# Tensor-engine issue order in the phase-A handover between the two batch groups, and a small tidy-up of the statistics chain

A Trainium2 kernel in raw Bass, reviewed for correctness before it was run.

## The reference

~~~python
import numpy as np
import jax
import jax.numpy as jnp
def _softmax(x, axis=-1):
    return jax.nn.softmax(x, axis=axis)
def _gelu(x):
    return jax.nn.gelu(x, approximate=True)
def _silu(x):
    return jax.nn.silu(x)
def _sigmoid(x):
    return jax.nn.sigmoid(x)
def _layernorm(x, axis=-1, eps=1e-05):
    m = jnp.mean(x, axis=axis, keepdims=True)
    v = jnp.var(x, axis=axis, keepdims=True)
    return (x - m) / jnp.sqrt(v + eps)
def _scatter_add(tgt, idx, src, axis=0):
    return tgt.at[idx].add(src)
def _segment_sum(src, seg, n):
    return jax.ops.segment_sum(src, seg, n)
kernel_name = 'mk_conv_preact_d2_conv_nchw1024_r4_b82f04'
def setup_inputs(seed: int=0):
    np.random.seed(seed)
    _w = jnp.asarray
    def _rec_inputs():
        import jax
        import jax.numpy as jnp
        _gk = jax.random.key(seed)
        x = -7.109e-06 + 0.09999 * jax.random.normal(jax.random.fold_in(_gk, 1), (16, 256, 16, 16), jnp.float32)
        return x
    x = _rec_inputs()
    def _L0_conv_setup():
        import jax, jax.numpy as jnp
        import numpy as np
        B, N, Fh, T, K, C = (16, 256, 16, 16, 3, 16)
        def _col_softmax(S):
            return jax.nn.softmax(S, axis=1)
        key = jax.random.key(seed)
        ks = jax.random.split(key, 16)
        rn = lambda k, shape, s: jax.random.normal(k, shape, dtype=jnp.float32) * s
        x = rn(ks[0], (B, N, Fh, T), 0.1)
        cheb = rn(ks[1], (K, N, N), 1.0 / np.sqrt(N))
        Theta = rn(ks[2], (K, Fh, C), (2.0 / (Fh + C)) ** 0.5)
        W1 = rn(ks[3], (T,), T ** (-0.5))
        W2 = rn(ks[4], (Fh, T), (2.0 / (Fh + T)) ** 0.5)
        W3 = rn(ks[5], (Fh,), Fh ** (-0.5))
        b_s = jnp.zeros((1, N, N), jnp.float32)
        V_s = rn(ks[6], (N, N), N ** (-0.5))
        U1 = rn(ks[7], (N,), N ** (-0.5))
        U2 = rn(ks[8], (Fh, N), (2.0 / (Fh + N)) ** 0.5)
        U3 = rn(ks[9], (Fh,), Fh ** (-0.5))
        b_e = jnp.zeros((1, T, T), jnp.float32)
        V_e = rn(ks[10], (T, T), T ** (-0.5))
        tw = rn(ks[11], (C, C, 1, 3), (2.0 / (C * 3)) ** 0.5)
        tb = jnp.zeros((C,), jnp.float32)
        rw = rn(ks[12], (C, Fh), (2.0 / Fh) ** 0.5)
        rb = jnp.zeros((C,), jnp.float32)
        gamma = jnp.ones((C,), jnp.float32)
        beta = jnp.zeros((C,), jnp.float32)
        return dict(x=x, cheb=cheb, Theta=Theta, W1=W1, W2=W2, W3=W3, b_s=b_s, V_s=V_s, U1=U1, U2=U2, U3=U3, b_e=b_e, V_e=V_e, tw=tw, tb=tb, rw=rw, rb=rb, gamma=gamma, beta=beta)
    _L0_conv_all = _L0_conv_setup()
    _L0_conv_in = {k: v for k, v in _L0_conv_all.items() if k in ('cheb', 'Theta', 'W1', 'W2', 'W3', 'b_s', 'V_s', 'U1', 'U2', 'U3', 'b_e', 'V_e', 'tw', 'tb', 'rw', 'rb', 'gamma', 'beta')}
    del _L0_conv_all
    def _L1_conv_setup():
        import jax, jax.numpy as jnp
        import numpy as np
        B, C, H, W = (2, 256, 16, 16)
        E, TOP_K = (8, 2)
        FFN = C
        key = jax.random.key(seed)
        ks = jax.random.split(key, 5)
        s = 0.02
        return {'hidden_states': jax.random.normal(ks[0], (B, C, H, W), jnp.float32), 'gate_w': jax.random.normal(ks[1], (E, C), jnp.float32) * s, 'w1': jax.random.normal(ks[2], (E, FFN, C), jnp.float32) * s, 'w2': jax.random.normal(ks[3], (E, C, FFN), jnp.float32) * s, 'w3': jax.random.normal(ks[4], (E, FFN, C), jnp.float32) * s}
    _L1_conv_all = _L1_conv_setup()
    _L1_conv_in = {k: v for k, v in _L1_conv_all.items() if k in ('gate_w', 'w1', 'w2', 'w3')}
    del _L1_conv_all
    return {'x': x, 'L0_conv_cheb': _L0_conv_in['cheb'], 'L0_conv_Theta': _L0_conv_in['Theta'], 'L0_conv_W1': _L0_conv_in['W1'], 'L0_conv_W2': _L0_conv_in['W2'], 'L0_conv_W3': _L0_conv_in['W3'], 'L0_conv_b_s': _L0_conv_in['b_s'], 'L0_conv_V_s': _L0_conv_in['V_s'], 'L0_conv_U1': _L0_conv_in['U1'], 'L0_conv_U2': _L0_conv_in['U2'], 'L0_conv_U3': _L0_conv_in['U3'], 'L0_conv_b_e': _L0_conv_in['b_e'], 'L0_conv_V_e': _L0_conv_in['V_e'], 'L0_conv_tw': _L0_conv_in['tw'], 'L0_conv_tb': _L0_conv_in['tb'], 'L0_conv_rw': _L0_conv_in['rw'], 'L0_conv_rb': _L0_conv_in['rb'], 'L0_conv_gamma': _L0_conv_in['gamma'], 'L0_conv_beta': _L0_conv_in['beta'], 'L1_conv_gate_w': _L1_conv_in['gate_w'], 'L1_conv_w1': _L1_conv_in['w1'], 'L1_conv_w2': _L1_conv_in['w2'], 'L1_conv_w3': _L1_conv_in['w3']}
def reference(x, L0_conv_cheb, L0_conv_Theta, L0_conv_W1, L0_conv_W2, L0_conv_W3, L0_conv_b_s, L0_conv_V_s, L0_conv_U1, L0_conv_U2, L0_conv_U3, L0_conv_b_e, L0_conv_V_e, L0_conv_tw, L0_conv_tb, L0_conv_rw, L0_conv_rb, L0_conv_gamma, L0_conv_beta, L1_conv_gate_w, L1_conv_w1, L1_conv_w2, L1_conv_w3):
    import jax
    import jax.numpy as jnp
    def _L0_conv_ref(x, cheb, Theta, W1, W2, W3, b_s, V_s, U1, U2, U3, b_e, V_e, tw, tb, rw, rb, gamma, beta):
        import jax, jax.numpy as jnp
        import numpy as np
        B, N, Fh, T, K, C = (16, 256, 16, 16, 3, 16)
        def _col_softmax(S):
            return jax.nn.softmax(S, axis=1)
        lhs = jnp.einsum('bnft,n->btf', x, U1) @ U2
        rhs = jnp.einsum('f,bnft->bnt', U3, x)
        prod = jnp.einsum('btn,bns->bts', lhs, rhs)
        E = jnp.einsum('kj,bij->bik', V_e, jax.nn.sigmoid(prod + b_e))
        E = _col_softmax(E)
        x_tat = jnp.einsum('bnfj,bjt->bnft', x, E)
        lhs2 = jnp.einsum('bnft,t->bnf', x_tat, W1) @ W2
        rhs2 = jnp.einsum('f,bnft->btn', W3, x_tat)
        prod2 = jnp.einsum('bnt,btm->bnm', lhs2, rhs2)
        S = jnp.einsum('kj,bij->bik', V_s, jax.nn.sigmoid(prod2 + b_s))
        S = _col_softmax(S)
        out = jnp.zeros((B, N, C, T), x.dtype)
        for k in range(cheb.shape[0]):
            r = jnp.einsum('mn,bmn,bmft->bnft', cheb[k], S, x)
            out = out + jnp.einsum('bnft,fo->bnot', r, Theta[k])
        sg = jax.nn.relu(out)
        tc = jax.lax.conv_general_dilated(sg.transpose(0, 2, 1, 3), tw, (1, 1), ((0, 0), (1, 1)), dimension_numbers=('NCHW', 'OIHW', 'NCHW'))
        tc = (tc + tb[None, :, None, None]).transpose(0, 2, 1, 3)
        res = jnp.einsum('bnft,of->bnot', x, rw) + rb[None, None, :, None]
        y = jax.nn.relu(res + tc)
        mu = jnp.mean(y, axis=-1, keepdims=True)
        var = jnp.var(y, axis=-1, keepdims=True)
        return (y - mu) / jnp.sqrt(var + 1e-05) * gamma + beta
    def _L1_conv_ref(hidden_states, gate_w, w1, w2, w3):
        import jax, jax.numpy as jnp
        import numpy as np
        B, C, H, W = (2, 256, 16, 16)
        E, TOP_K = (8, 2)
        FFN = C
        b, c = (hidden_states.shape[0], hidden_states.shape[1])
        space = hidden_states.shape[2:]
        x = jnp.transpose(hidden_states, (0, 2, 3, 1)).reshape(-1, c)
        logits = x @ gate_w.T
        probs = jax.nn.softmax(logits.astype(jnp.float32), axis=-1)
        rw, sel = jax.lax.top_k(probs, TOP_K)
        rw = rw / jnp.sum(rw, axis=-1, keepdims=True)
        rw = rw.astype(x.dtype)
        combine = jnp.sum(jax.nn.one_hot(sel, E, dtype=x.dtype) * rw[..., None], axis=1)
        out = jnp.zeros_like(x)
        for e in range(E):
            h = jax.nn.gelu(x @ w1[e].T, approximate=False) * (x @ w3[e].T)
            out = out + combine[:, e:e + 1] * (h @ w2[e].T)
        out = out.reshape(b, *space, c)
        return jnp.transpose(out, (0, 3, 1, 2))
    def _gn(v, G=32, eps=1e-05):
        B_, C_, H_, W_ = v.shape
        g = v.reshape(B_, G, C_ // G, H_, W_)
        m = jnp.mean(g, axis=(2, 3, 4), keepdims=True)
        s = jnp.var(g, axis=(2, 3, 4), keepdims=True)
        return ((g - m) / jnp.sqrt(s + eps)).reshape(v.shape)
    def _ln_c(v, eps=1e-06):
        m = jnp.mean(v, axis=1, keepdims=True)
        s = jnp.var(v, axis=1, keepdims=True)
        return (v - m) / jnp.sqrt(s + eps)
    def _ln_t(v, eps=1e-05):
        m = jnp.mean(v, axis=-1, keepdims=True)
        s = jnp.var(v, axis=-1, keepdims=True)
        return (v - m) / jnp.sqrt(s + eps)
    def _to_tokens(v):
        B_, C_, H_, W_ = v.shape
        return v.reshape(B_, C_, H_ * W_).transpose(0, 2, 1)
    def _from_tokens(t, like):
        B_, C_, H_, W_ = like.shape
        return t.transpose(0, 2, 1).reshape(B_, C_, H_, W_)
    x = x + _L0_conv_ref(_gn(x), L0_conv_cheb, L0_conv_Theta, L0_conv_W1, L0_conv_W2, L0_conv_W3, L0_conv_b_s, L0_conv_V_s, L0_conv_U1, L0_conv_U2, L0_conv_U3, L0_conv_b_e, L0_conv_V_e, L0_conv_tw, L0_conv_tb, L0_conv_rw, L0_conv_rb, L0_conv_gamma, L0_conv_beta)
    x = x + _L1_conv_ref(_gn(x), L1_conv_gate_w, L1_conv_w1, L1_conv_w2, L1_conv_w3)
    return x
_drawn_inputs = setup_inputs
def setup_inputs(seed=0):
    import zlib
    import numpy as np
    out = dict(_drawn_inputs(seed))
    spreads = {'L0_conv_b_s': (0.0, 0.8),
     'L0_conv_b_e': (0.0, 0.8),
     'L0_conv_tb': (0.0, 0.1),
     'L0_conv_rb': (0.0, 0.1),
     'L0_conv_gamma': (1.0, 0.2),
     'L0_conv_beta': (0.0, 0.1)}
    factors = {'L0_conv_cheb': 8.0,
     'L0_conv_Theta': 8.0,
     'L0_conv_W1': 8.0,
     'L0_conv_W2': 8.0,
     'L0_conv_W3': 8.0,
     'L0_conv_V_s': 8.0,
     'L0_conv_U1': 8.0,
     'L0_conv_U2': 8.0,
     'L0_conv_U3': 8.0,
     'L0_conv_V_e': 8.0,
     'L0_conv_tw': 8.0,
     'L1_conv_gate_w': 4.551,
     'L1_conv_w1': 4.073,
     'L1_conv_w2': 3.937,
     'L1_conv_w3': 3.953}
    for name, (base, spread) in spreads.items():
        noise = np.random.default_rng([zlib.crc32(name.encode()), seed]).standard_normal(out[name].shape)
        drawn = base * np.exp(spread * noise) if base else spread * noise
        out[name] = jnp.asarray(drawn.astype(out[name].dtype))
    for name, factor in factors.items():
        out[name] = (out[name] * factor).astype(out[name].dtype)
    return out
~~~

## The kernel before

This version deadlocked:

~~~text
DeadlockException: Deadlock detected!
simulate(): machine quiescent with 33 timeline(s) still parked — deadlock:
  core 0 I-1787: parked on SemWait { wait: SyncWait { sync_type: semaphore, id: 120, ant_name: Some("a_tr"), wait_mode: sem_ge_imm, wait_value: Some(17), wait_reg: None }, receive_overhead_ns: 8 }
  core 0 I-1789: parked on DeviceAcquire { device: Engine { engine: Activation, component: WAIT_STAGE }, role: OTHER, parts: DeviceParts { mask: 65535, mode: 0 } }
  core 0 I-1791: parked on DeviceAcquire { device: Engine { engine: Activation, component: WAIT_STAGE }, role: OTHER, parts: DeviceParts { mask: 65535, mode: 0 } }
  core 0 I-1793: parked on DeviceAcquire { device: Engine { engine: Activation, component: WAIT_STAGE }, role: OTHER, parts: DeviceParts { mask: 65535, mode: 0 } }
  core 0 I-1795: parked on DeviceAcquire { device: Engine { engine: Activation, component: WAIT_STAGE }, role: OTHER, parts: DeviceParts { mask: 65535, mode: 0 } }
  core 0 I-2509: parked on SemWait { wait: SyncWait { sync_type: semaphore, id: 135, ant_name: Some("a_gh"), wait_mode: sem_ge_imm, wait_value: Some(2), wait_reg: None }, receive_overhead_ns: 8 }
  core 0 I-3085: parked on SemWait { wait: SyncWait { sync_type: semaphore, id: 134, ant_name: Some("a_rep"), wait_mode: sem_ge_imm, wait_value: Some(1), wait_reg: None }, receive_overhead_ns: 7 }
[cut]
~~~

Parts that the change does not touch are left out, as marked.

~~~python
from contextlib import ExitStack
import concourse.bass as bass
from concourse import mybir
F32 = mybir.dt.float32
I32 = mybir.dt.int32
BF16 = mybir.dt.bfloat16
ALU = mybir.AluOpType
ACT = mybir.ActivationFunctionType
AX = mybir.AxisListType.X
P = 128
B, N, F, T = 16, 256, 16, 16
C = N // P
FT = F * T
TH = P // F
H = FT // P
K = 3
BAND = (TH + 1) * F
GB = 8
GROUPS = B // GB
LOADS = 4
PAIRS = GB // 2
E = 8
TT = FT // P
TOKENS = B * FT
CAP = TOKENS + P
ROW = N + 2
TILES = 2 * TOKENS // P + E
EPS = 1e-5
BITS = E.bit_length() - 1
AHEAD = 6
START = 2
ID, TRI, ONE, GRP = 0, P, 2 * P, 3 * P
BLK = 4 * P
DSC = BLK + TH + 4
EBASE = DSC + E
TIDX = EBASE + E
PCOL = TIDX + TILES
REP = PCOL + 1
NCONST = REP + FT
SIZES = dict(theta=K * 16, rw=16, tw=3 * 16, w2=T, w3=1, tb=16, rb=16, gamma=T, beta=T,
             u3=F, uu=C * 48, gate=C * E, vet=T, bet=T, w1=1)
COL, NSMALL = {}, 0
# ... lines 43 to 45 left out
NV = C * 16 + C
MAGIC = 1597463007.0
def done(b):
    return b + (1 + START)
class Steps:
    def __init__(self, eng, sem, turn, per_turn):
        self.eng, self.sem, self.base, self.per, self.n = eng, sem, turn * per_turn, per_turn, 0
    def __call__(self, ins):
        ins.then_inc(self.sem, 1)
# ... lines 55 to 61 left out
    def close(self):
        assert self.n == self.per, (self.n, self.per)
def weave(*chains, along=()):
    chains = list(chains)
# ... lines 66 to 79 left out
def build(nc, x, consts, small, cheb, vst, bst, w13t, w2t, xrows, yrows, out):
    with ExitStack() as ctx:
        def sb(name, shape, dt=F32):
            return ctx.enter_context(nc.sbuf_tensor(name, [P] + shape, dt))
        def sem(name):
            return ctx.enter_context(nc.semaphore(name))
        bank = [ctx.enter_context(nc.psum_tensor(f"bank{i}", [P, 512], F32)) for i in range(8)]
# ... lines 87 to 110 left out
        A = work[:, zs:zs + As].rearrange("p (b c k n) -> p b c k n", b=2, c=C, k=K)
# ... lines 112 to 181 left out
        ld_c = sem("ld_c"); ld_w = sem("ld_w"); ld_m = sem("ld_m")
        ld_x = [sem(f"ld_x{i}") for i in range(LOADS)]
        wkp = sem("wkp"); consts_ready = sem("consts_ready"); zeros_ready = sem("zeros_ready")
        a_v = sem("a_v"); a_hv = sem("a_hv"); a_w = sem("a_w")
# ... lines 186 to 217 left out
        def _(sp):
            sp.dma_start(cst[:], consts).then_inc(ld_c, 16)
            sp.dma_start(sml[:], small).then_inc(ld_c, 16)
            n = B // LOADS
            for g in range(LOADS):
                sp.dma_start(xs[:, g * n:(g + 1) * n], x_v[:, g * n:(g + 1) * n]).then_inc(ld_x[g], 16)
            sp.dma_start(chebs[:], cheb).then_inc(ld_w, 16)
            sp.dma_start(vs[:], vst).then_inc(ld_w, 16)
            sp.dma_start(bs[:], bst).then_inc(ld_w, 16)
            for dst, src in ((w13, w13t), (w2, w2t)):
                sp.dma_start(dst[:], src).then_inc(ld_m, 16)
            sp.wait_ge(fill_ready, 1)
            sp.dma_start(xrows[E * CAP:E * CAP + P, :], fill[:]).then_inc(fill_done, 16)
            sp.wait_ge(fill_rows, 1)
            fill_behind(sp, range(E // 2))
            sp.wait_ge(tables, 1)
            sp.wait_ge(fill_done, 16 * (E + 1))
            for q in range(2):
                sp.wait_ge(sc_done[q], 16 * 2 * TT * (B // 2))
            def load_tile(t, q):
                r = sp.value_load(itab[0:1, 1, bass.ds(t, 1)], min_val=0, max_val=E * CAP)
                sp.dma_start(xt[:, q], xrows[bass.ds(r, P), :]).then_inc(c_ld[q], 16)
            load_tile(0, 0)
            load_tile(1, 1)
            with sp.Fori(0, TILES // 2 - 1) as i:
                for q in range(2):
                    sp.wait_ge(c_ld[q], 16 * (i + 1))
                    sp.sem_inc(c_in, 1)
                    sp.wait_ge(c_tr, 2 * i + (q + 1))
                    sp.wait_ge(c_de, 2 * i + (q + 1))
                    load_tile(2 * i + (q + 2), q)
            for q in range(2):
                sp.wait_ge(c_ld[q], 16 * (TILES // 2))
                sp.sem_inc(c_in, 1)
            for q in range(4):
                sp.wait_ge(c_st[q], 16 * (TILES // 4))
            def load_d(b, q):
                sp.dma_start(yy[:, q, 0], y_v[:, 0, b]).then_inc(d_ld[q], 16)
                sp.dma_start(yy[:, q, 1], y_v[:, 1, b]).then_inc(d_ld[q], 16)
            def landed(q, pairs):
                sp.wait_ge(d_ld[q], 32 * pairs)
                sp.sem_inc(d_in, 1)
            for q in range(4):
                load_d(q, q)
            landed(0, 1)
            landed(1, 1)
            with sp.Fori(0, B // 4 - 1) as i:
                for q in range(4):
                    landed((q + 2) % 4, i + (1 if q < 2 else 2))
                    sp.wait_ge(d_s, 4 * i + (q + 1 + START))
                    load_d(4 * i + (q + 4), q)
            landed(2, B // 4)
            landed(3, B // 4)
        @block.tensor
        def _(pe):
            mm = nc.tensor.matmul
            for n in "b_gh b_pr b_L b_tr b_z b_main b_conv b_g1 b_g2 b_tk b_gt b_lg b_pf".split():
                pe.sem_inc(s[n], START)
            for c in (a_tr, c_up, c_dn, c_ht):
                pe.sem_inc(c, START)
            pe.wait_ge(ld_c, 32)
            def norm_mean(g):
                pe.wait_ge(a_stat, g + 1)
                mm(bank[0][:, 0:GB * C], cs(GRP, P), mv[:, :, 0], start=True, stop=True).then_inc(a_mean, 1)
            def norm_var(g):
                pe.wait_ge(a_q, g + 1)
                mm(bank[0][:, 0:GB * C], cs(GRP, P), gd[:, 2], start=True, stop=True).then_inc(a_var, 1)
            def turn_x(g, j):
                pe.wait_ge(a_xnv, GB * g + (j + 1))
                pe.wait_ge(a_xna, GB * g + (j + 1))
                pe.wait_ge(a_xT, GB * g + (j + 1))
                for h in range(H):
                    for c in range(C):
                        last = nc.tensor.transpose(bank[1 + j % 2][:, (h * C + c) * P:(h * C + c + 1) * P],
                                                   xn[:, j, c, h * P:(h + 1) * P], ident)
                last.then_inc(a_tr, 1)
            def through_u(g, jj):
                u = PAIRS * g + jj
                if u >= 2:
                    pe.wait_ge(a_um, u - 1)
                for c in range(C):
                    last = mm(bank[3 + jj % 2][0:48, :], sm("uu")[:, c * 48:(c + 1) * 48], xn[:, 2 * jj:2 * jj + 2, c],
                              start=(c == 0), stop=(c == C - 1))
                last.then_inc(a_uq, 1)
            def pair(g, jj):
                turn_x(g, 2 * jj)
                turn_x(g, 2 * jj + 1)
                through_u(g, jj)
            def temporal_product(g):
                pe.wait_ge(a_ca, g + 1)
                pe.wait_ge(a_es, g)
                pe.nop(nofuse=True)
                for j in range(GB):
                    last = mm(bank[5][0:T, j * T:(j + 1) * T], ca[0:T, 0, j], ca[0:T, 1, j], start=True, stop=True)
                last.then_inc(a_pr, 1)
            def temporal_logits(g):
                pe.wait_ge(a_th, g + 1)
                pe.nop(nofuse=True)
                mm(bank[5][0:T, 0:GB * T], sml[0:T, COL["vet"]:COL["vet"] + T],
                   eb[0:T, 1].rearrange("p b t -> p (b t)"), start=True, stop=True).then_inc(a_er, 1)
            def turn_attention(g):
                pe.wait_ge(a_et, g + 1)
                pe.nop(nofuse=True)
                for j in range(GB):
                    last = mm(bank[6][0:T, j * (T + 1):(j + 1) * (T + 1)], eb[0:T, 0, j], i16w1[0:T, :],
                              start=True, stop=True)
                last.then_inc(a_ej, 1)
            def spread(g):
                pe.wait_ge(a_ec, g + 1)
                for h in range(H):
                    last = mm(bank[7][:, h * GB * (T + 1):(h + 1) * GB * (T + 1)],
                              cst[0:T, REP + h * P:REP + (h + 1) * P], ej[0:T].rearrange("p b t -> p (b t)"),
                              start=True, stop=True)
                last.then_inc(a_rep, 1)
            norm_mean(0)
            norm_var(0)
            for jj in range(PAIRS):
                pair(0, jj)
            norm_mean(1)
            norm_var(1)
            temporal_product(0)
            pair(1, 0)
            temporal_logits(0)
            pair(1, 1)
            turn_attention(0)
            pair(1, 2)
            spread(0)
            pair(1, 3)
            temporal_product(1)
            temporal_logits(1)
            turn_attention(1)
            spread(1)
            def mix(b, p):
                pe.wait_ge(s["b_lr"], done(b - 1))
                if not isinstance(b, int) or b >= 5:
                    pe.wait_ge(s["b_tkc"], done(b - 5))
                pe.wait_ge(s["b_gb"], done(b))
                for h in range(H):
                    last = mm(bank[0][0:48, 0:N], ghb[:, p, h], xT[:, b, h], start=(h == 0), stop=(h == H - 1))
                last.then_inc(s["b_gh"], 1)
            def product(b, p):
                pe.wait_ge(s["b_lr"], done(b))
                pe.wait_ge(s["b_exp"], done(b - 1))
                for c in range(C):
                    last = mm(bank[1][:, c * N:(c + 1) * N], lr[0:T, p, N + c * P:N + (c + 1) * P],
                              lr[0:T, p, 0:N], start=True, stop=True)
                last.then_inc(s["b_pr"], 1)
            def logits(b, p):
                pe.wait_ge(s["b_th"], done(b))
                for c in range(C):
                    for j in range(C):
                        last = mm(bank[1][:, c * N:(c + 1) * N], vs[:, j, c * P:(c + 1) * P], sg[:, p, j],
                                  start=(j == 0), stop=(j == C - 1))
                last.then_inc(s["b_L"], 1)
            def turn_softmax(b, p):
                pe.wait_ge(s["b_pn"], done(b))
                pe.wait_ge(s["b_A"], done(b - 1))
                if not isinstance(b, int) or b >= 4:
                    pe.wait_ge(s["b_sh"], done(b - 4))
                for m in range(C):
                    for n in range(C):
                        last = nc.tensor.transpose(bank[3][:, m * N + n * P:m * N + (n + 1) * P],
                                                   pn[:, n, m * P:(m + 1) * P], ident)
                last.then_inc(s["b_tr"], 1)
            def features(b, p, c):
                pe.wait_ge(s["b_xb"], done(b))
                for h in range(H):
                    pe.wait_ge(s["b_zc"], (b * 4 + (c * H + h)) + (START - 1))
                    mm(bank[4 + h][:, 0:K * P], xTb[:, p, h, c * P:(c + 1) * P],
                       thetabd[:].rearrange("p k t o -> p (k t o)"), start=True, stop=True).then_inc(s["b_z"], 1)
            def graph(b, p, h, c):
                if h == 0 and c == 0:
                    pe.wait_ge(s["b_A"], done(b))
                    pe.wait_ge(s["b_zc"], (b * 4 + 4) + START)
                    pe.wait_ge(s["b_relu"], done(b - 1))
                for k in range(K):
                    last = mm(bank[6][:, h * N:(h + 1) * N], z[:, p, c, k, h], A[:, p, c, k],
                              start=(c == 0 and k == 0), stop=(c == C - 1 and k == K - 1))
                if h == H - 1 and c == C - 1:
                    last.then_inc(s["b_main"], 1)
            def conv(b, p):
                pe.wait_ge(s["b_relu"], done(b))
                pe.wait_ge(s["b_y"], done(b - 1))
                for c in range(C):
                    o = bank[7][:, c * FT:(c + 1) * FT]
                    for h in range(H):
                        mm(o[:, h * P:(h + 1) * P], xTb[:, p, h, c * P:(c + 1) * P],
                           rwbd[:].rearrange("p t o -> p (t o)"), start=(c == 0 and h == 0), stop=False,
                           skip_group_check=True)
                    for h in range(H):
                        a = h * (FT - BAND)
                        last = mm(o[:, a:a + BAND], sgT[:, h, c * P:(c + 1) * P], convm[:, h],
                                  start=False, stop=(c == C - 1 and h == H - 1), skip_group_check=True)
                last.then_inc(s["b_conv"], 1)
            def gn_mean(b, p):
                pe.wait_ge(s["b_st"], done(b))
                pe.wait_ge(s["b_slot"], done(b - 2))
                mm(bank[2][:, 0:C], cs(GRP, P), mv2[:, :, 0], start=True, stop=True).then_inc(s["b_g1"], 1)
            def gn_var(b, p):
                pe.wait_ge(s["b_q"], done(b))
                mm(bank[2][:, 0:C], cs(GRP, P), gd2[:, 2], start=True, stop=True).then_inc(s["b_g2"], 1)
            def tokens(b, p):
                pe.wait_ge(s["b_xn"], done(b))
                pe.wait_ge(s["b_lr"], done(min(b + 4, B - 1) if isinstance(b, int) else b + 4))
                pe.wait_ge(s["b_A"], done(min(b + 3, B - 1) if isinstance(b, int) else b + 3))
                for c in range(C):
                    last = mm(bank[3][0:E, 0:FT], sm("gate")[:, c * E:(c + 1) * E], xn2[:, c], start=(c == 0),
                              stop=(c == C - 1))
                last.then_inc(s["b_gt"], 1)
                for k in range(TT):
                    for c in range(C):
                        last = nc.tensor.transpose(bank[0][:, k * N + c * P:k * N + (c + 1) * P],
                                                   xn2[:, c, k * P:(k + 1) * P], ident)
                last.then_inc(s["b_tk"], 1)
            def turn_logits(b, p):
                pe.wait_ge(s["b_gtc"], done(b))
                pe.nop(nofuse=True)
                for k in range(TT):
                    last = nc.tensor.transpose(bank[3][:, FT + k * E:FT + (k + 1) * E], lgT[0:E, k * P:(k + 1) * P],
                                               cst[0:E, ID:ID + E])
                last.then_inc(s["b_lg"], 1)
            def prefix(b, p):
                pe.wait_ge(s["b_nb"], done(min(b + 1, B - 1) if isinstance(b, int) else b + 1))
                pe.wait_ge(s["b_M"], done(b))
                mm(bank[2][:, 64:64 + E], tri[:], mb[:, 0], start=True, stop=True)
                mm(bank[2][:, 72:72 + E], tri[:], mb[:, 1], start=True, stop=False)
                mm(bank[2][:, 72:72 + E], one[:], mb[:, 0], start=False, stop=True)
                mm(bank[2][:, 80:80 + E], one[:], mb[:, 0], start=True, stop=False)
                mm(bank[2][:, 80:80 + E], one[:], mb[:, 1], start=False, stop=True).then_inc(s["b_pf"], 1)
            def turn(i, q, ahead2, ahead1, now, back1, back2, back3):
                if ahead1:
                    logits(i + 1, 1 - q)
                if now:
                    graph(i, q, 0, 0)
                    graph(i, q, 0, 1)
                if ahead2:
                    mix(i + 2, q)
                if back2:
                    gn_mean(i - 2, q)
                if now:
                    graph(i, q, 1, 0)
                if ahead1:
                    turn_softmax(i + 1, 1 - q)
                if back2:
                    gn_var(i - 2, q)
                if now:
                    graph(i, q, 1, 1)
                if ahead1:
                    features(i + 1, 1 - q, 0)
                if ahead2:
                    product(i + 2, q)
                if now:
                    conv(i, q)
# ... lines 471 to 479 left out
            pe.wait_ge(ld_w, 48)
            pe.wait_ge(a_gh, GROUPS)
            schedule(pe, turn)
            pe.wait_ge(ld_m, 32)
# ... lines 484 to 718 left out
        def _(pool):
# ... lines 720 to 722 left out
            nc.gpsimd.memset(gh[:], 0.0).then_inc(wkp, 1)
            nc.gpsimd.memset(cnt[:], 0.0).then_inc(wkp, 1)
            nc.gpsimd.memset(fill[:], 0.0).then_inc(wkp, 1)
            pool.wait_ge(ld_c, 32)
            pool.wait_ge(wkp, 3)
            nc.gpsimd.tensor_scalar(fill[:, N:N + 1], cs(PCOL, 1), float(TOKENS), None, ALU.add).then_inc(wkp, 1)
            nc.gpsimd.tensor_scalar(fill[:, N + 1:N + 2], cs(PCOL, 1), 0.0, -1.0, ALU.mult, ALU.add).then_inc(wkp, 1)
            for k in range(TT):
                ins = nc.gpsimd.tensor_scalar(tok[:, k:k + 1], cs(PCOL, 1), float(k * P), None, ALU.add)
                ins.then_inc(wkp, 1)
            pool.wait_ge(wkp, 5 + TT)
            pool.sem_inc(fill_ready, 1)
            pool.sem_inc(zeros_ready, 1)
            G = nc.gpsimd
            blk3 = lambda n: blk.rearrange("p (t u) -> p t u", u=1).to_broadcast([P, TH, n])
            over_t = lambda a: a.rearrange("p (u n) -> p u n", u=1).to_broadcast([P, TH, a.shape[1]])
            step = Steps(pool, wkp, 1, 5 + TT)
            step.per = H * 3 + K + 5
            for k in range(K):
                G.tensor_tensor(thetabd[:, k], over_t(sm("theta")[:, k * 16:(k + 1) * 16]), blk3(16), ALU.mult
                                ).then_inc(wkp, 1)
            G.tensor_tensor(rwbd[:], over_t(sm("rw")), blk3(16), ALU.mult).then_inc(wkp, 1)
            G.tensor_copy(tri[:], cs(TRI, P)).then_inc(wkp, 1)
            G.tensor_copy(one[:], cs(ONE, P)).then_inc(wkp, 1)
            step.n = K + 3
            step(G.tensor_tensor(negb[:], sm("tb"), sm("rb"), ALU.add))
            step(G.tensor_scalar(negb[:], negb[:], -1.0, None, ALU.mult))
            for h in range(H):
                def band(out_, dt):
                    q = BLK + dt + (1 - h)
                    on = cst[:, q:q + TH + 1].rearrange("p (t u) -> p t u", u=1).to_broadcast([P, TH + 1, 16])
                    w = sm("tw")[:, dt * 16:(dt + 1) * 16].rearrange("p (u n) -> p u n", u=1).to_broadcast([P, TH + 1, 16])
                    return G.tensor_tensor(out_.rearrange("p (t o) -> p t o", o=16), w, on, ALU.mult)
                band(convm[:, h], 0)
                band(convt[:, 0], 1)
                step(band(convt[:, 1], 2))
                step(G.tensor_tensor(convm[:, h], convm[:, h], convt[:, 0], ALU.add))
                step(G.tensor_tensor(convm[:, h], convm[:, h], convt[:, 1], ALU.add))
            step.close()
            pool.sem_inc(consts_ready, 1)
            def ln_out(b, p):
                pool.wait_ge(s["b_dn"], done(b))
                step = Steps(pool, p_x1, b, 2)
                over = lambda a: a.rearrange("p (u t) -> p u t", u=1).to_broadcast([P, C * 16, T])
                flat = lambda a: a.rearrange("p c (o t) -> p (c o) t", t=T)
                step(nc.gpsimd.tensor_tensor(flat(yg[:]), flat(y[:, p]), over(sm("gamma")), ALU.mult))
                step(nc.gpsimd.tensor_tensor(flat(yg[:]), flat(yg[:]), over(sm("beta")), ALU.add))
                step.close()
                nc.gpsimd.tensor_tensor(xs[:, b], xs[:, b], yg[:], ALU.add).then_inc(s["b_x1"], 1)
            def scatter(b, q):
                pool.wait_ge(s["b_slot"], done(b))
                pool.wait_ge(s["b_tkc"], done(b))
                pool.nop(nofuse=True)
                for w in range(2):
                    for k in range(TT):
                        pool.indirect_dma_start(
                            xrows, bass.IndirectOffsetOnAxis(ap=slot[:, q, w, k:k + 1], axis=0),
                            xtok[:, q, k], None).then_inc(sc_done[q], 16)
            def landed(q, b):
                pool.wait_ge(sc_done[q], (b + (2 - q)) * (16 * TT))
                pool.sem_inc(s["b_sc"], 1)
            def turn(i, q, ahead2, ahead1, now, back1, back2, back3):
                if not isinstance(i, int) or i >= 4:
                    landed(q, i - 4)
                if back1:
                    ln_out(i - 1, 1 - q)
                if back3:
                    scatter(i - 3, 1 - q)
            pool.wait_ge(a_gh, GROUPS)
            schedule(pool, turn)
            landed((B - 1) % 2, B - 1)
            pool.sem_inc(c_di, 4)
            def put_rows(t, q):
                pool.wait_ge(c_de, t + 1)
                pool.nop(nofuse=True)
                nc.gpsimd.tensor_copy(dest[:, q], dn[:, 1, q]).then_inc(c_di, 1)
                pool.wait_ge(c_y, t + (1 + START))
                pool.wait_ge(c_di, t + (1 + 4))
                pool.nop(nofuse=True)
                pool.indirect_dma_start(yrows, bass.IndirectOffsetOnAxis(ap=dest[:, q], axis=0),
                                        yo[:, q], None, bounds_check=2 * TOKENS - 1, oob_is_err=False
                                        ).then_inc(c_st[q], 16)
            for q in range(3):
                put_rows(q, q)
            with pool.Fori(0, TILES // 4 - 1) as i:
                for q in range(4):
                    put_rows(4 * i + (q + 3), (q + 3) % 4)
                    pool.wait_ge(c_st[q], 16 * (i + 1))
                    pool.sem_inc(c_out, 1)
            put_rows(TILES - 1, 3)
            for q in range(4):
                pool.wait_ge(c_st[q], 16 * (TILES // 4))
        @block.vector
        def _(dve):
            V = nc.vector
            for n in "b_gb b_bs b_max b_rec b_A b_y b_cen b_var b_dn b_st b_q b_nb b_sh b_M b_slot".split():
                dve.sem_inc(s[n], START)
            dve.wait_ge(ld_c, 32)
            V.tensor_copy(mk[0:32], sml[0:32, COL["u3"]:COL["u3"] + F])
            V.tensor_copy(mk[32:48], cst[32:48, ID + 32:ID + 48])
            V.tensor_copy(i16w1[0:T, 0:T], cst[0:T, ID:ID + T])
            V.tensor_copy(i16w1[0:T, T:T + 1], sml[0:T, COL["w1"]:COL["w1"] + 1])
            def reciprocal_root(step, v, out_):
                bits, guess = v[:, 1].bitcast(I32), out_
                yield from step.then(V.tensor_scalar(bits, v[:, 0].bitcast(I32), 1, None, ALU.arith_shift_right))
                yield from step.then(V.tensor_scalar(guess.bitcast(I32), bits, -1.0, MAGIC, ALU.mult, ALU.add))
                for last in (False, False, True):
                    yield from step.then(V.tensor_tensor(v[:, 2], v[:, 0], guess, ALU.mult))
                    yield from step.then(V.scalar_tensor_tensor(out=v[:, 3], in0=v[:, 2], scalar=-0.5, in1=guess, op0=ALU.mult,
                                                op1=ALU.mult))
                    if last:
                        yield from step.then(V.scalar_tensor_tensor(out=v[:, 3], in0=v[:, 3], scalar=0.5, in1=guess, op0=ALU.add,
                                                    op1=ALU.mult))
                        yield from step.then(V.tensor_tensor(guess, guess, v[:, 3], ALU.add))
                    else:
                        yield from step.then(V.scalar_tensor_tensor(out=guess, in0=v[:, 3], scalar=1.5, in1=guess, op0=ALU.add,
                                                    op1=ALU.mult))
            def run(chain):
                for _ in chain:
                    pass
            GC = GB * C
            mask = mk[0:48].rearrange("p (u f) -> p u f", u=1).to_broadcast([48, 2 * T, F])
            wide = lambda a: a.rearrange("p (b u) -> p b u", u=1).to_broadcast([T, GB, T])
            def stats(g):
                step = Steps(dve, a_w, g, 1)
                per = GC * LOADS // GROUPS // 4
                for j in range(GC):
                    if j % 8 == 0:
                        dve.wait_ge(ld_x[(GC * g + j) // 8], 16)
                    ins = V.bn_stats(st6[:, j], xs[:, GB * g + j // C, j % C])
                    if j < GC - 1:
                        yield
                yield from step.then(ins)
                step.close()
                dve.nop(nofuse=True)
                for j in range(GC):
                    ins = V.bn_aggr(mv[:, j], st6[:, j])
                ins.then_inc(a_stat, 1)
                yield
            def norm(g):
                step = Steps(dve, a_hv, g, 16)
                dve.wait_ge(a_mean, g + 1)
                V.tensor_copy(gd[:, 1], bank[0][:, 0:GC])
                yield from step.then(V.tensor_tensor(gd[:, 0], mv[:, :, 0], bank[0][:, 0:GC], ALU.subtract))
                yield from step.then(V.tensor_tensor(gd[:, 0], gd[:, 0], gd[:, 0], ALU.mult))
                V.tensor_tensor(gd[:, 2], gd[:, 0], mv[:, :, 1], ALU.add).then_inc(a_q, 1)
                yield
                dve.wait_ge(a_var, g + 1)
                if g:
                    dve.wait_ge(a_xna, GB * g)
                yield from step.then(V.tensor_scalar(vq[:, 0, 0:GC], bank[0][:, 0:GC], EPS, None, ALU.add))
                yield from reciprocal_root(step, vq[:, :, 0:GC], gr[:, 0])
                yield from step.then(V.scalar_tensor_tensor(out=gr[:, 1], in0=gd[:, 1], scalar=-1.0, in1=gr[:, 0],
                                                            op0=ALU.mult, op1=ALU.mult))
                step.close()
                dve.sem_inc(a_nb, 1)
            def normalise_x(g):
                for j in range(GB):
                    if g:
                        dve.wait_ge(a_tr, GB * (g - 1) + (j + 1 + START))
                        dve.wait_ge(a_uq, PAIRS * (g - 1) + (j // 2 + 1))
                    V.tensor_scalar(xn[:, j, 0].rearrange("p (t f) -> p f t", f=F),
                                    xs[:, GB * g + j, 0].rearrange("p (f t) -> p f t", t=T),
                                    gr[:, 0, j * C:j * C + 1], gr[:, 1, j * C:j * C + 1], ALU.mult, ALU.add
                                    ).then_inc(a_xnv, 1)
                    yield
            def factors(g, step):
                flat = lambda a: a.rearrange("p b t -> p (b t)")
                half = GB // 2
                for jj in range(PAIRS):
                    dve.wait_ge(a_uq, PAIRS * g + (jj + 1))
                    V.tensor_tensor(uq[0:48, jj * 2 * T:(jj + 1) * 2 * T],
                                    bank[3 + jj % 2][0:48, :].rearrange("p (j f) -> p j f", f=F),
                                    mask, ALU.mult).then_inc(a_um, 1)
                    yield
                    if jj % 2 == 1:
                        w = jj // 2
                        dve.wait_ge(a_um, PAIRS * g + (jj + 1))
                        if g and w == 0:
                            dve.wait_ge(a_pr, g)
                        yield from step.then(V.tensor_reduce(flat(ca[0:48, 0, w * half:(w + 1) * half]),
                                                             uq[0:48, w * half * T:(w + 1) * half * T], AX, ALU.add))
                V.tensor_copy(flat(ca[0:T, 1]), flat(ca[32:32 + T, 0])).then_inc(a_ca, 1)
                yield
            def attend(g, step):
                dve.wait_ge(a_pr, g + 1)
                bet = sml[0:T, COL["bet"]:COL["bet"] + T].rearrange("p (u t) -> p u t", u=1).to_broadcast([T, GB, T])
                e5 = bank[5][0:T, 0:GB * T].rearrange("p (b t) -> p b t", b=GB)
                V.tensor_tensor(eb[0:T, 0], e5, bet, ALU.add).then_inc(a_pb, 1)
                yield
                dve.wait_ge(a_er, g + 1)
                yield from step.then(V.tensor_reduce(es[0:T, 0], e5, AX, ALU.max))
                V.tensor_tensor(eb[0:T, 0], e5, wide(es[0:T, 0]), ALU.subtract).then_inc(a_es, 1)
                yield
                dve.wait_ge(a_ex, g + 1)
                yield from step.then(V.tensor_reduce(es[0:T, 1], eb[0:T, 2], AX, ALU.add))
                yield from step.then(V.reciprocal(es[0:T, 2], es[0:T, 1]))
                V.tensor_tensor(eb[0:T, 0], eb[0:T, 2], wide(es[0:T, 2]), ALU.mult).then_inc(a_et, 1)
                yield
                dve.wait_ge(a_ej, g + 1)
                V.tensor_copy(ej[0:T].rearrange("p b t -> p (b t)"), bank[6][0:T, 0:GB * (T + 1)]).then_inc(a_ec, 1)
                yield
                dve.wait_ge(a_rep, g + 1)
                for h in range(H):
                    r7 = bank[7][:, h * GB * (T + 1):(h + 1) * GB * (T + 1)].rearrange("p (b t) -> p b t", b=GB)
                    gg = gh[:, GB * g:GB * (g + 1), h]
                    yield from step.then(V.tensor_copy(es[:, 3], r7[:, :, T]))
                    V.tensor_tensor(gg[:, :, 0:T], sm("w2").rearrange("p (u t) -> p u t", u=1).to_broadcast([P, GB, T]),
                                    es[:, 3].rearrange("p (b u) -> p b u", u=1).to_broadcast([P, GB, T]), ALU.mult)
                    yield from step.then(V.tensor_scalar(gg[:, :, 32:32 + T], r7[:, :, 0:T], sm("w3"), None, ALU.mult))
                step.close()
                dve.sem_inc(a_gh, 1)
            steps = [Steps(dve, a_v, g, 9) for g in range(GROUPS)]
            second = stats(1)
            run(stats(0))
            weave(norm(0), along=(second,))
            run(normalise_x(0))
            weave(factors(0, steps[0]), along=(second,))
            run(second)
            run(norm(1))
            first = attend(0, steps[0])
            weave(normalise_x(1), along=(first,))
            later = factors(1, steps[1])
            weave(first, along=(later,))
            run(later)
            dve.wait_ge(zeros_ready, 1)
            run(attend(1, steps[1]))
            def fetch_mix(b, p):
                dve.wait_ge(s["b_gh"], done(b - 2))
                V.tensor_copy(ghb[:, p], gh[:, b]).then_inc(s["b_gb"], 1)
            def add_bs(b, p):
                dve.wait_ge(s["b_pr"], done(b))
                dve.wait_ge(s["b_L"], done(b - 2))
                V.tensor_tensor(sg[:, p].rearrange("p c n -> p (c n)"), bank[1][:, :],
                                bs[:].rearrange("p c n -> p (c n)"), ALU.add).then_inc(s["b_bs"], 1)
                yield
            def row_max(b, p):
                dve.wait_ge(s["b_L"], done(b))
                step = Steps(dve, v_mx, b, 1)
                yield from step.then(V.tensor_reduce(nmx[:, p, 0], bank[1][:, :].rearrange("p (c n) -> p c n", c=C),
                                                     AX, ALU.max))
                step.close()
                V.tensor_scalar(nmx[:, p, 1], nmx[:, p, 0], -0.5, None, ALU.mult).then_inc(s["b_max"], 1)
                yield
            def recip(b, p):
                dve.wait_ge(s["b_exp"], done(b))
                V.reciprocal(es2[:, p, 1], es2[:, p, 0]).then_inc(s["b_rec"], 1)
                yield
            def weigh(b, p):
                dve.wait_ge(s["b_tr"], done(b))
                dve.wait_ge(s["b_main"], done(b - 2))
# ... lines 974 to 998 left out
            LN, GN = slice(0, C * 16), slice(C * 16, NV)
# ... lines 1000 to 1245 left out
def kernel(**inputs):
# ... lines 1247 to 1255 left out
    down = lambda a: np.tile(a, (TH, 1))
    every = lambda a: np.tile(a.reshape(1, -1), (P, 1))
# ... lines 1258 to 1282 left out
    args = {k: nc.dram_tensor(f"{k}_in", v.shape, F32, kind="ExternalInput").ap() for k, v in arrays.items()}
    xrows = nc.dram_tensor("xrows", (E * CAP + P, ROW), F32, kind="Internal").ap()
    yrows = nc.dram_tensor("yrows", (2 * TOKENS + P, N), F32, kind="Internal").ap()
    out = nc.dram_tensor("out", (B, N, F, T), F32, kind="ExternalOutput").ap()
# ... lines 1287 to 1290 left out
~~~

## The change

The change breaks the cycle that stopped the previous run. The vector engine waited for the spread of group 0's attention, while the tensor engine waited for group 1's first masked factor before issuing that spread. `pair(1, 2)` is opened up so that `spread(0)` is issued after the two transposes and before `through_u(1, 2)`. An unused local, `per`, is also dropped from `stats`.

~~~diff
--- before.py
+++ after.py
@@ -339,10 +339,12 @@
             pair(1, 0)
             temporal_logits(0)
             pair(1, 1)
             turn_attention(0)
-            pair(1, 2)
+            turn_x(1, 4)
+            turn_x(1, 5)
             spread(0)
+            through_u(1, 2)
             pair(1, 3)
             temporal_product(1)
             temporal_logits(1)
             turn_attention(1)
@@ -844,9 +846,8 @@
             mask = mk[0:48].rearrange("p (u f) -> p u f", u=1).to_broadcast([48, 2 * T, F])
             wide = lambda a: a.rearrange("p (b u) -> p b u", u=1).to_broadcast([T, GB, T])
             def stats(g):
                 step = Steps(dve, a_w, g, 1)
-                per = GC * LOADS // GROUPS // 4
                 for j in range(GC):
                     if j % 8 == 0:
                         dve.wait_ge(ld_x[(GC * g + j) // 8], 16)
                     ins = V.bn_stats(st6[:, j], xs[:, GB * g + j // C, j % C])
~~~

## The check

The check is the build for the chip, then a run in the instruction-level simulator with its race detector on. The run must end, and the outputs must be finite and agree with the reference within bounds. The ways it can end:

A. it passes
B. a data race: two accesses to the same memory (SBUF, PSUM or DRAM) that nothing orders, a PSUM bank conflict among them
C. a semaphore race: a wait that different increments can meet, or an increment or clear that is not ordered with a wait and can change what the wait sees
D. deadlock or hang: instructions wait on each other for ever, whether the build finds the cycle, the simulator stops, or the run times out
E. NaN or inf turns up in an output or on the way
F. wrong values: finite, but they differ from the reference by more than the check allows
G. a read of memory that was never written or still holds another tile's data, or an access out of bounds
H. the build refuses the kernel: no space, an operand or instruction that the hardware rules do not allow, or a check of the builder such as low-precision accumulation
I. the chip stops the program with an error

## The review, before the run

**The old cycle.** `a_tr` starts at 2, so Activation's wait for 17 means that 15 transposes are needed and 14 are done: eight of group 0 and six of group 1. The tensor engine was therefore past `turn_x(1, 5)` and stopped in `through_u(1, 2)`. There u = 6, and `pe.wait_ge(a_um, u - 1)` asks for 5. Group 0 supplies four, and the fifth comes from `factors(1)`. The vector engine sat before that, at `dve.wait_ge(a_rep, g + 1)` in `attend(0)`.

**The new order.** `spread(0)` needs `a_ec >= 1`, which `attend(0)` raises just before it waits on `a_rep`. The two transposes ahead of it already completed in the stalled run. So `a_rep` reaches 1 and `attend(0)` goes on.
- `factors(1)` jj=0 and jj=1 need `a_uq` 5 and 6, from `through_u(1, 0)` and `through_u(1, 1)`; both are done. They raise `a_um` to 5 and 6.
- `through_u(1, 2)` needs 5 and `through_u(1, 3)` needs 6. They raise `a_uq` to 7 and 8 for jj=2 and jj=3.
- `turn_x(1, 6)` releases Activation's wait for 17. `temporal_product(1)` then needs `a_ca >= 2` and `a_es >= 1`, and both arrive.

The known cycle is closed.

**PSUM.** `spread` alone uses bank 7 in phase A. `spread(1)` waits for `a_ec >= 2`, which follows group 0's reads of bank 7 in vector order. Bank 3 is rewritten by `through_u(1, 2)` only after `a_um >= 5`. Bank 5 is guarded by `a_es`, and bank 6 by `a_et` following the copy into `ej`. Safe.

**Shared step counter `a_v`.** `attend(0)` and `factors(1)` are woven on one semaphore with bases 0 and 9. The weave body is not shown. With one advance per turn, eight or nine advances of `attend(0)` happen beside `normalise_x(1)`. Its ninth increment then precedes the first reduction of `factors(1)`, which is number 10, so the waits line up. Seven advances would still not stop the engine.

**Other reuse.** `ca` is rewritten after `a_pr >= 1`, `xn` after `a_tr` and `a_uq`, and `gr` after `a_xna`. `per` in `stats` had no reader. Arithmetic, shapes and dtypes are unchanged.

**Least trusted: `gh`.** GpSimd clears all of it with `nc.gpsimd.memset(gh[:], 0.0).then_inc(wkp, 1)` and later does `pool.sem_inc(zeros_ready, 1)`. `attend` writes into `gh`: `gg = gh[:, GB * g:GB * (g + 1), h]`, columns 0:16 and 32:48. The vector engine's only visible wait, `dve.wait_ge(zeros_ready, 1)`, stands after `weave(first, along=(later,))` and `run(later)`, directly before `run(attend(1, steps[1]))`.

`first` is `attend(0)`, so group 0's `gh` writes are issued before that wait. The previous run stopped on `a_rep`, one statement before the first of these writes, so they were never exercised. This change lets them run.

No other route from GpSimd to the vector engine is visible by then:
- The tensor engine waits on `ld_c`, vector and Activation semaphores in phase A, none raised by GpSimd.
- The `ld_x` loads are issued by SP before it waits on `fill_ready`.
- `a_pr`, `a_er`, `a_ej` and `a_rep` come from the tensor engine, and `a_ex` from Activation.

Only an early wait in the Activation code, which is not shown, for example on `consts_ready`, `zeros_ready` or `fill_ready`, would order the memset before the write. Activation has little reason to wait on GpSimd that early. In time the memset runs long before, so the values would probably be right. But two engines write the same bytes of `gh` with no semaphore between them, and a happens-before detector reports that.

Phase B is untouched, and its hidden parts cannot be checked here.

Chances: A 0.27, B 0.58, C 0.04, D 0.05, E 0.01, F 0.03, G 0.01, H 0.005, I 0.005.

Forecast: B.

## The result

The version failed with a data race.

~~~text
RaceCondition: Single-core race (core 0)
WRITE(gh) without proper synchronization with prior op WRITE(gh) which is Pool instruction #5, but this WRITE is only synchronized with Pool instructions through #4.
Prior Instruction I-2469 :  PL Memset out=[dt.float32@gh_set:[[1536, 128], [1, 1536]]] mode=Const constant=0  update:S[wkp]++1
Current Instruction I-3087 : DVE TensorTensor wait:S[a_v]>=6 out=[dt.float32@gh_set:[[1536, 128], [96, 8], [1, 16]]] in=[dt.float32@sml_set+112:[[354, 128], [0, 8], [1, 16]], dt.float32@es_set+24:[[32, 128], [1, 8], [0, 16]]] op=AluOpType.mult 
~~~

## The repair

A later version passed the same check. Against the failing version:

~~~diff
--- before.py
+++ after.py
@@ -935,24 +935,24 @@
                 dve.sem_inc(a_gh, 1)
             steps = [Steps(dve, a_v, g, 9) for g in range(GROUPS)]
             second = stats(1)
             run(stats(0))
             weave(norm(0), along=(second,))
             run(normalise_x(0))
             weave(factors(0, steps[0]), along=(second,))
             run(second)
             run(norm(1))
+            dve.wait_ge(zeros_ready, 1)
             first = attend(0, steps[0])
             weave(normalise_x(1), along=(first,))
             later = factors(1, steps[1])
             weave(first, along=(later,))
             run(later)
-            dve.wait_ge(zeros_ready, 1)
             run(attend(1, steps[1]))
             def fetch_mix(b, p):
                 dve.wait_ge(s["b_gh"], done(b - 2))
                 V.tensor_copy(ghb[:, p], gh[:, b]).then_inc(s["b_gb"], 1)
             def add_bs(b, p):
                 dve.wait_ge(s["b_pr"], done(b))
                 dve.wait_ge(s["b_L"], done(b - 2))
                 V.tensor_tensor(sg[:, p].rearrange("p c n -> p (c n)"), bank[1][:, :],
                                 bs[:].rearrange("p c n -> p (c n)"), ALU.add).then_inc(s["b_bs"], 1)
~~~

## Which parts matter

Each of these was run through the same check:

- only the part of the repair at lines 944 to 944 (from `first = attend(0, steps[0])`) of the failing version: passed the check
- only the part of the repair at lines 949 to 949 (from `dve.wait_ge(zeros_ready, 1)`) of the failing version: failed with a data race, as before

## Why

**The fault.** GpSimd clears the whole of `gh` with `nc.gpsimd.memset(gh[:], 0.0).then_inc(wkp, 1)`. It announces the clear through `pool.wait_ge(wkp, 5 + TT)` followed by `pool.sem_inc(zeros_ready, 1)`. With TT = 2 that wait asks for 7, which is three memsets, two `fill` columns and two `tok` columns, so `zeros_ready` does stand for a finished clear.

The vector engine asks for it too late. `first = attend(0, steps[0])` is driven by `weave(normalise_x(1), along=(first,))` and `weave(first, along=(later,))`. The line `dve.wait_ge(zeros_ready, 1)` comes only after `run(later)`. Group 0's writes into `gh` are therefore issued before the wait, and only group 1's come after it.

**How the message comes about.** The current instruction can be identified by counting.
- Its output steps by 96 over 8 batches and takes 16 columns, with no offset. That is `gg[:, :, 0:T]` for g = 0, h = 0.
- Its wait is `a_v` >= 6. Group 0's first six steps on `a_v` are two reductions in `factors(0)`, then in `attend(0)` the max, the sum, the reciprocal and the h = 0 copy into `es[:, 3]`. The copy is number 6.

So I-3087 is the first write that `attend` makes into `gh`. Its printed wait is on the vector engine's own counter. The checker finds that the vector engine is ordered behind Pool instructions only through #4, while the memset I-2469 is #5. Both write the same bytes, hence the race.

**Why it appeared now.** In the deadlocked run I-3085 was parked on `a_rep` >= 1. That is the wait in front of these writes, so they were never reached. Moving `spread(0)` ahead of `through_u(1, 2)` let `a_rep` rise and exposed a misplaced wait that the change had not touched. Dropping `per` has nothing to do with it.

**The repair.** The inserted `dve.wait_ge(zeros_ready, 1)` before `first = attend(0, steps[0])` is the cure, and the run with that line alone passed. Calling `attend` only creates a generator, so the wait is emitted before any of its instructions. It orders the memset's completion before every `gh` write of either group. It is a real order, not a way to quiet the checker.

It cannot close a new cycle in the lines shown. Up to `zeros_ready`, GpSimd's printed waits are only `ld_c` and its own `wkp`.

Deleting the later wait is tidying. With that deletion alone the run failed with a data race as before. With the early wait in place the later one is redundant, since both ask for `zeros_ready` >= 1 and the vector queue is in order.

**Not settled.** The shown lines do not say what orders the vector engine behind Pool instructions through #4. No run shows wrong values from this race. The version passed with only the one line added, so nothing else in the change needed repair for this check.

## On a chip

It could do harm, but probably would not in practice: the memset prints no wait and stands early in GpSimd's program, while the `gh` write comes after loads, statistics and several cross-engine handovers. If the memset did land later, it would put zeros over group 0's factors. The Trainium skill, "Trainium Architecture — The Big Picture", says engines synchronise only through semaphores and calls unsynchronised access to the same memory a real hazard; the timing judgement rests on the code, and no chip run is shown.

## The review in hindsight

The forecast was right, in cause and in letter. The deciding step placed the wait in emission order: "`first` is `attend(0)`, so group 0's `gh` writes are issued before that wait." It did not take the presence of `dve.wait_ge(zeros_ready, 1)` as cover for both groups.

The second useful step tied the fault to the earlier deadlock, noting that the previous run stopped on `a_rep` just short of these writes, "so they were never exercised."

The review then looked for another route from GpSimd to the vector engine. It left open a wait in the Activation code that was not shown, and the checker's "only synchronized with Pool instructions through #4" closed that. Its reading that the known cycle was cured also held, since the run passed the old `a_rep` stop and the one-line repair passed the check. No real flaw stands out.

## What to carry to other kernels

When a change frees a deadlock, check the code just beyond the old stopping point as if it were new, because the stopped run did not exercise its ordering. For a buffer that one engine clears and another fills, find the first write in emission order and confirm that the wait on the clear stands before it, for every group. With chains built from Python generators, follow where each is advanced, not where it is created. A wait placed before the last group's chain does not cover an earlier group's chain woven in above it.
